# A change to a kernel

A Trainium2 kernel in raw Bass. Each change is traced through the code before it is run; then its result is given, and at the end why.

## The inputs

The reference program's inputs, by name, type and shape:

~~~text
r_dense_features: float32 [2048, 128]
ids: int32 [2048, 26]
tbl_0: float32 [125000, 128]
tbl_1: float32 [1000, 128]
tbl_2: float32 [1250, 128]
tbl_3: float32 [1250, 128]
tbl_4: float32 [12500, 128]
tbl_5: float32 [1250, 128]
tbl_6: float32 [12500, 128]
tbl_7: float32 [1000, 128]
tbl_8: float32 [12500, 128]
tbl_9: float32 [12500, 128]
tbl_10: float32 [1000, 128]
tbl_11: float32 [12500, 128]
tbl_12: float32 [1250, 128]
tbl_13: float32 [12500, 128]
tbl_14: float32 [12500, 128]
tbl_15: float32 [12500, 128]
tbl_16: float32 [1250, 128]
tbl_17: float32 [1000, 128]
tbl_18: float32 [1250, 128]
tbl_19: float32 [1250, 128]
tbl_20: float32 [1000, 128]
tbl_21: float32 [1250, 128]
tbl_22: float32 [1000, 128]
tbl_23: float32 [1250, 128]
tbl_24: float32 [1250, 128]
tbl_25: float32 [1250, 128]
W_top1: float32 [607, 512]
b_top1: float32 [512]
W_top2: float32 [512, 256]
b_top2: float32 [256]
W_top3: float32 [256, 1]
~~~

## The kernel

This version passes the check below.

~~~python
from contextlib import ExitStack
import numpy as np
import concourse.bass as bass
from concourse import mybir
F32 = mybir.dt.float32
F32R = mybir.dt.float32r
F16 = mybir.dt.float16
I32 = mybir.dt.int32
ALU = mybir.AluOpType
ACT = mybir.ActivationFunctionType
BATCH = 2048
D = 128
NF = 26
VOCAB = [125000, 1000, 1250, 1250, 12500, 1250, 12500, 1000, 12500, 12500, 1000, 12500, 1250,
         12500, 12500, 12500, 1250, 1000, 1250, 1250, 1000, 1250, 1000, 1250, 1250, 1250]
NP = 7
PICKED = sorted(range(NF), key=lambda f: (VOCAB[f], f))[:NP]
KR = 125
CHS = [VOCAB[f] // KR for f in PICKED]
assert all(VOCAB[f] % KR == 0 and VOCAB[f] <= 2048 for f in PICKED)
GATHERED = [f for f in range(NF) if f not in PICKED]
NV = NF + 1
VECTORS = [NF] + GATHERED + PICKED
NR = 1 + len(GATHERED)
SLOT = 32
P = 128
TILES = BATCH // P
PAIRS_OF_TILES = TILES // 2
H1, H2 = 512, 256
M1, M2 = H1 // P, H2 // P
SHIFTS = NV // 2
NPAIR = NV * SHIFTS
KT = 3
ROWS = NV // KT
KP = ROWS * SHIFTS
WIDE = NV + SHIFTS
GROUP = 4
NG = (NR + GROUP - 1) // GROUP
GROUPS = [list(range(g * GROUP, min(g * GROUP + GROUP, NR))) for g in range(NG)]
GATHERS = [sum(s > 0 for s in slots) for slots in GROUPS]
LOOK = [list(range(k, min(k + 2, NP))) for k in range(0, NP, 2)]
LOOKS = len(LOOK)
LOOK_CH = max(sum(CHS[k] for k in ks) for ks in LOOK)
HOTS = 2
assert LOOKS % HOTS == 0
TBANKS = 3
STAGES = [[[("turn", 0), ("turn", 1)],
           [("turn", 2), ("turn", 3)],
           [("turn", 4)]],
          [[("look", 0), ("turn", 0)],
           [("turn", 1), ("turn", 2)],
           [("look", 1), ("turn", 3), ("look", 2), ("look", 3), ("turn", 4)]]]
LAST_STAGES = [[("turn", 0)], [("turn", 1), ("turn", 2)], [("turn", 3)], [("turn", 4)]]
PASSAGE = [(q, kind, g) for q in range(2) for stage in STAGES[q] for kind, g in stage]
BANK = {x: n % TBANKS for n, x in enumerate(PASSAGE)}
SPREAD_AT = {(0, "turn", 3): 0, (1, "turn", 0): 2, (1, "look", 2): 3}
SPREAD_IN_PRODUCTS = 1
GRAM_BANKS = 2
QUADS = 4
PER_QUAD = P // QUADS
PER_BANK = PER_QUAD // GRAM_BANKS
def pair_rows():
    rows = []
    for i in range(NV):
        for t in range(1, SHIFTS + 1):
            a, b = sorted((VECTORS[i], VECTORS[(i + t) % NV]))
            if b == NF:
                rows.append(D + a)
            else:
                rows.append(D + NF + a * NF - a * (a + 1) // 2 + b - a - 1)
    return rows
def build(nc, dense, ids, ids_picked, tables, w1_pairs, w1_dense, b1, w2, b2, w3, out):
    with ExitStack() as ctx:
        def sb(name, shape, dt=F32):
            return ctx.enter_context(nc.sbuf_tensor(name, shape, dt))
        def sem(name):
            return ctx.enter_context(nc.semaphore(name))
        ident = sb("ident", [P, P])
        w1p = sb("w1p", [KP, KT, H1])
        w1d = sb("w1d", [D, 2, H1])
        w1x = sb("w1x", [D, H1])
        w2s = sb("w2s", [P, M1, H2])
        w3s = sb("w3s", [P, M2])
        b1s = sb("b1s", [P, M1])
        b2s = sb("b2s", [P, M2])
        idx = [sb(f"idx{q}", [P, NF], I32) for q in range(2)]
        rows = [sb(f"rows{q}", [P, NR, D]) for q in range(2)]
        emb = [sb(f"emb{q}", [D, P, SLOT]) for q in range(2)]
        xT = [sb(f"xT{q}", [D, P]) for q in range(2)]
        raw = [sb(f"raw{j}", [KR, max(CHS), D]) for j in range(2)]
        high = [sb(f"high{k}", [KR, CHS[k], D], F32R) for k in range(NP)]
        low = [sb(f"low{k}", [KR, CHS[k], D], F32R) for k in range(NP)]
        row_i = {ch: sb(f"row_i{ch}", [KR, ch], I32) for ch in sorted(set(CHS))}
        row_f = {ch: sb(f"row_f{ch}", [KR, ch]) for ch in sorted(set(CHS))}
        ids_int = sb("ids_int", [P, TILES * NP], I32)
        ids_h = sb("ids_h", [P, 2 * NP], F16)
        ident_h = sb("ident_h", [P, P], F16)
        hot = [sb(f"hot{r}", [KR, LOOK_CH, 2 * P], F32R) for r in range(HOTS)]
        side = sb("side", [D, NP, P])
        gram = sb("gram", [P, SLOT, WIDE])
        packed = sb("packed", [P, NPAIR])
        feat = sb("feat", [KP, KT, P])
        h1 = sb("h1", [P, M1, P])
        h2 = sb("h2", [P, M2, P])
        y_sb = sb("y_sb", [1, P])
        psT = [ctx.enter_context(nc.psum_tensor(f"psT{b}", [P, GROUP, P], F32)) for b in range(TBANKS)]
        psG = ctx.enter_context(nc.psum_tensor("psG", [P, GRAM_BANKS, 512], F32))
        psI = ctx.enter_context(nc.psum_tensor("psI", [P, 2, 2 * P], F32))
        psH1 = ctx.enter_context(nc.psum_tensor("psH1", [P, M1, P], F32))
        psF = ctx.enter_context(nc.psum_tensor("psF", [P, 4, P], F32))
        psH2 = psF
        psY = psF[0:1, KT, :]
        consts_loaded = sem("consts_loaded")
        picks_loaded = sem("picks_loaded")
        ident_zeroed = sem("ident_zeroed")
        ident_ready = sem("ident_ready")
        pads_zeroed = sem("pads_zeroed")
        w1x_ready = sem("w1x_ready")
        ids_loaded = [sem(f"ids_loaded{q}") for q in range(2)]
        dense_loaded = [sem(f"dense_loaded{q}") for q in range(2)]
        gathered = [[sem(f"gathered{q}_{g}") for g in range(NG)] for q in range(2)]
        raw_loaded = [sem(f"raw_loaded{j}") for j in range(2)]
        high_ready = sem("high_ready")
        low_ready = sem("low_ready")
        ident_h_ready = sem("ident_h_ready")
        rows_numbered = sem("rows_numbered")
        row_f_ready = sem("row_f_ready")
        ids_h_ready = sem("ids_h_ready")
        ids_spread = sem("ids_spread")
        hot_ready = sem("hot_ready")
        looked_up = sem("looked_up")
        transposed = sem("transposed")
        turn_moved = sem("turn_moved")
        look_moved = sem("look_moved")
        placed = sem("placed")
        gram_done = sem("gram_done")
        gram_turned = sem("gram_turned")
        packed_ready = sem("packed_ready")
        feat_turned = sem("feat_turned")
        feat_ready = sem("feat_ready")
        l1_done = sem("l1_done")
        h1_ready = sem("h1_ready")
        l2_done = sem("l2_done")
        h2_ready = sem("h2_ready")
        l3_done = sem("l3_done")
        y_copied = sem("y_copied")
        y_stored = sem("y_stored")
        N_CONSTS = 6
        def moved(pair, x):
            q, kind, g = x
            if kind == "look":
                return look_moved, LOOKS * pair + (LOOKS + g + 1)
            return turn_moved, 2 * NG * pair + (NG * q + g + 1)
        def previous(pair, x, looks):
            first = [(1, "look", g) for g in range(LOOKS)]
            past = PASSAGE if not isinstance(pair, int) or pair > 0 else first
            now = [y for y in PASSAGE if looks or y[1] == "turn"]
            now = now[:now.index(x)]
            for these, which in ((now, pair), (past, pair - 1)):
                for y in reversed(these):
                    if BANK[y] == BANK[x]:
                        return moved(which, y)
            return None
        def before(pair, q):
            return (pair, 0) if q else (pair - 1, 1)
        block = ctx.enter_context(nc.Block())
        @block.sync
        def _(sp):
            def load(pair, q, fresh):
                if not fresh:
                    sp.wait_ge(transposed, 2 * NG * pair + (NG * q - NG))
                at = bass.ds((2 * pair + q) * P, P)
                sp.dma_start(idx[q][:, :], ids[at, :]).then_inc(ids_loaded[q], 16)
                sp.dma_start(rows[q][:, 0, :], dense[at, :]).then_inc(dense_loaded[q], 16)
            sp.dma_start(ids_int[:, :], ids_picked).then_inc(picks_loaded, 16)
            load(0, 0, True)
            for k, f in enumerate(PICKED):
                if k == 2:
                    load(0, 1, True)
                if k >= 2:
                    sp.wait_ge(low_ready, k - 1)
                sp.dma_start(raw[k % 2][:, 0:CHS[k], :], tables[f].rearrange("(p c) d -> p c d", c=CHS[k])).then_inc(raw_loaded[k % 2], 16)
            sp.dma_start(w1d[:, :, :], w1_dense).then_inc(consts_loaded, 16)
            sp.dma_start(w1p[:, :, :], w1_pairs).then_inc(consts_loaded, 16)
            sp.dma_start(b1s[:, :], b1).then_inc(consts_loaded, 16)
            sp.dma_start(w2s[:, :, :], w2).then_inc(consts_loaded, 16)
            sp.dma_start(b2s[:, :], b2).then_inc(consts_loaded, 16)
            sp.dma_start(w3s[:, :], w3).then_inc(consts_loaded, 16)
            with sp.Fori(1, PAIRS_OF_TILES) as pair:
                load(pair, 0, False)
                load(pair, 1, False)
        @block.gpsimd
        def _(pool):
            nc.gpsimd.memset(ident[:, :], 0.0).then_inc(ident_zeroed, 1)
            pool.wait_ge(ident_zeroed, 1)
            nc.gpsimd.affine_select(out=ident[:, :], in_=ident[:, :], compare_op=ALU.not_equal, fill=1.0,
                                    base=0, pattern=[[-1, P]], channel_multiplier=1).then_inc(ident_ready, 1)
            for ch in row_i:
                nc.gpsimd.iota(row_i[ch][:, :], pattern=[[1, ch]], base=0, channel_multiplier=ch).then_inc(rows_numbered, 1)
            freed = pool.alloc_register("freed")
            def gather(pair, q, fresh):
                pool.wait_ge(ids_loaded[q], 16 * pair + 16)
                for g, slots in enumerate(GROUPS):
                    if not fresh:
                        pool.wait_ge(transposed, freed)
                        pool.reg_add(freed, freed, 1)
                    for s in slots:
                        if s > 0:
                            f = VECTORS[s]
                            pool.indirect_dma_start(
                                out=rows[q][:, s, :], out_offset=None, in_=tables[f],
                                in_offset=bass.IndirectOffsetOnAxis(ap=idx[q][:, f:f + 1], axis=0),
                            ).then_inc(gathered[q][g], 16)
            gather(0, 0, True)
            gather(0, 1, True)
            pool.reg_mov(freed, 1)
            with pool.Fori(1, PAIRS_OF_TILES) as pair:
                gather(pair, 0, False)
                gather(pair, 1, False)
        @block.scalar
        def _(act):
            def emb_free(pair, q):
                act.wait_ge(gram_done, 2 * pair + (q - 1))
            def move_look(pair, g, fresh):
                bank = psT[BANK[1, "look", g]][:, :, :].rearrange("d (s t) b -> d t s b", t=2)
                act.wait_ge(looked_up, LOOKS * pair + (g + 1))
                if not fresh:
                    emb_free(pair, 0)
                    act.wait_ge(placed, pair)
                ks = LOOK[g]
                nc.scalar.copy(emb[0][:, :, NR + ks[0]:NR + ks[-1] + 1],
                               bank[:, 0, 0:len(ks), :].rearrange("d s b -> d b s"))
                nc.scalar.copy(side[:, ks[0]:ks[-1] + 1, :], bank[:, 1, 0:len(ks), :]).then_inc(look_moved, 1)
            def move_turn(pair, q, g, fresh):
                bank = psT[BANK[q, "turn", g]]
                act.wait_ge(transposed, 2 * NG * pair + (NG * q + g + 1))
                if not fresh:
                    emb_free(pair, q)
                slots = GROUPS[g]
                last = nc.scalar.copy(emb[q][:, :, slots[0]:slots[-1] + 1],
                                      bank[:, 0:len(slots), :].rearrange("d s b -> d b s"))
                if g == 0:
                    if not fresh:
                        act.wait_ge(l1_done, 2 * pair + (q - 1))
                    last = nc.scalar.copy(xT[q][:, :], bank[:, 0, :])
                last.then_inc(turn_moved, 1)
            def fill(pair, q, stage, fresh, looks):
                for kind, g in stage:
                    if kind == "turn":
                        move_turn(pair, q, g, fresh)
                    elif looks:
                        move_look(pair + 1, g, False)
            def take_features(pair, q):
                act.wait_ge(feat_turned, 2 * pair + (q + 1))
                act.wait_ge(l1_done, 2 * pair + q)
                nc.scalar.copy(feat[:, :, :], psF[0:KP, 0:KT, :]).then_inc(feat_ready, 1)
            def hidden1(pair, q):
                act.wait_ge(l1_done, 2 * pair + (q + 1))
                act.wait_ge(l2_done, 2 * pair + q)
                for m in range(M1):
                    nc.scalar.activation(h1[:, m, :], psH1[:, m, :], ACT.Relu,
                                         bias=b1s[:, m:m + 1]).then_inc(h1_ready, 1)
            def hidden2(pair, q):
                act.wait_ge(l2_done, 2 * pair + (q + 1))
                act.wait_ge(l3_done, 2 * pair + q)
                for m in range(M2):
                    nc.scalar.activation(h2[:, m, :], psH2[:, m, :], ACT.Relu,
                                         bias=b2s[:, m:m + 1]).then_inc(h2_ready, 1)
            def results(pair, q, pairs_before):
                act.wait_ge(l3_done, 2 * pair + (q + 1))
                if q == 1 or not isinstance(pairs_before, int) or pairs_before > 0:
                    act.wait_ge(y_stored, 32 * pair + 16 * q)
                nc.scalar.copy(y_sb[:, :], psY).then_inc(y_copied, 1)
                act.wait_ge(y_copied, 2 * pair + (q + 1))
                act.dma_start(out[:, bass.ds((2 * pair + q) * P, P)], y_sb[:, :]).then_inc(y_stored, 16)
            def step(pair, q, fresh, looks):
                fill(pair, q, STAGES[q][0], fresh, looks)
                if not fresh:
                    hidden2(pair - 1, q)
                fill(pair, q, STAGES[q][1], fresh, looks)
                if not fresh:
                    results(pair - 1, q, pair - 1)
                fill(pair, q, STAGES[q][2], fresh, looks)
                if not fresh or q == 1:
                    take_features(*before(pair, q))
                    hidden1(*before(pair, q))
            for k in range(NP):
                act.wait_ge(raw_loaded[k % 2], 16 * (k // 2 + 1))
                nc.scalar.copy(high[k][:, :, :], raw[k % 2][:, 0:CHS[k], :]).then_inc(high_ready, 1)
                if k >= 3 and k % 2 == 1:
                    move_look(0, (k - 3) // 2, True)
            for g in range((NP - 2) // 2, LOOKS):
                move_look(0, g, True)
            step(0, 0, True, True)
            step(0, 1, True, True)
            step(1, 0, False, True)
            step(1, 1, False, True)
            with act.Fori(2, PAIRS_OF_TILES - 1) as pair:
                step(pair, 0, False, True)
                step(pair, 1, False, True)
            final = PAIRS_OF_TILES - 1
            step(final, 0, False, False)
            fill(final, 1, LAST_STAGES[0], False, False)
            hidden2(final - 1, 1)
            results(final - 1, 1, final - 1)
            fill(final, 1, LAST_STAGES[1], False, False)
            take_features(final, 0)
            fill(final, 1, LAST_STAGES[2], False, False)
            hidden1(final, 0)
            fill(final, 1, LAST_STAGES[3], False, False)
            hidden2(final, 0)
            results(final, 0, final)
            take_features(final, 1)
            hidden1(final, 1)
            hidden2(final, 1)
            results(final, 1, final)
            act.wait_ge(y_stored, 16 * TILES)
        @block.vector
        def _(dve):
            def take_ids(pair, fresh):
                if not fresh:
                    dve.wait_ge(ids_spread, LOOKS * pair)
                nc.vector.tensor_copy(ids_h[:, :], ids_int[:, bass.ds(2 * NP * pair, 2 * NP)]).then_inc(ids_h_ready, 1)
            def mark(pair, g, fresh):
                dve.wait_ge(ids_spread, LOOKS * pair + (g + 1))
                if not fresh or g >= HOTS:
                    dve.wait_ge(looked_up, LOOKS * pair + (g + 1 - HOTS))
                at = 0
                for j, k in enumerate(LOOK[g]):
                    ch = CHS[k]
                    last = nc.vector.tensor_tensor(
                        hot[g % HOTS][:, at:at + ch, :], psI[0:KR, j, :].unsqueeze(1).broadcast_to([KR, ch, 2 * P]),
                        row_f[ch][:, :].unsqueeze(2).broadcast_to([KR, ch, 2 * P]), ALU.is_equal)
                    at += ch
                last.then_inc(hot_ready, 1)
            def place(pair, fresh):
                dve.wait_ge(look_moved, LOOKS * pair + LOOKS)
                if not fresh:
                    dve.wait_ge(gram_done, 2 * pair)
                nc.vector.tensor_copy(emb[1][:, :, NR:NR + NP],
                                      side[:, :, :].rearrange("d s b -> d b s")).then_inc(placed, 1)
            def turn_gram(pair, q):
                dve.wait_ge(gram_done, 2 * pair + (q + 1))
                dve.wait_ge(packed_ready, 2 * pair + q)
                for lo, n in ((0, NV), (NV, SHIFTS)):
                    src = psG[:, :, 0:PER_BANK * NV].rearrange("p k (g j) -> p j k g", j=NV)[:, 0:n, :, :]
                    dst = gram[:, :, lo:lo + n].rearrange("p i j -> p j i")
                    nc.vector.transpose(dst, src).then_inc(gram_turned, 1)
                dve.wait_ge(gram_turned, 4 * pair + (2 * q + 2))
                dve.wait_ge(feat_turned, 2 * pair + q)
                src = gram[:, :, :].rearrange("p i j -> p (i j)")[:, 1:NV * (WIDE + 1) + 1]
                src = src.rearrange("p (i j) -> p i j", j=WIDE + 1)[:, :, 0:SHIFTS]
                dst = packed[:, :].rearrange("p (i t) -> p i t", t=SHIFTS)
                nc.vector.tensor_copy(dst, src).then_inc(packed_ready, 1)
            for q in range(2):
                nc.vector.memset(emb[q][:, :, NV:SLOT], 0.0).then_inc(pads_zeroed, 1)
            dve.wait_ge(ident_ready, 1)
            nc.vector.tensor_copy(ident_h[:, :], ident[:, :]).then_inc(ident_h_ready, 1)
            dve.wait_ge(rows_numbered, len(row_i))
            for ch in row_i:
                nc.vector.tensor_copy(row_f[ch][:, :], row_i[ch][:, :]).then_inc(row_f_ready, 1)
            dve.wait_ge(row_f_ready, len(row_i))
            dve.wait_ge(picks_loaded, 16)
            take_ids(0, True)
            for g in range(LOOKS):
                mark(0, g, True)
                for k in LOOK[g]:
                    dve.wait_ge(high_ready, k + 1)
                    nc.vector.tensor_tensor(low[k][:, :, :], raw[k % 2][:, 0:CHS[k], :],
                                            high[k][:, :, :].bitcast(F32), ALU.subtract).then_inc(low_ready, 1)
            def step(pair, q, fresh, looks):
                if q == 0:
                    place(pair, fresh)
                if looks and q == 0:
                    take_ids(pair + 1, False)
                for x in PASSAGE:
                    if looks and x[0] == q and x in SPREAD_AT:
                        mark(pair + 1, SPREAD_AT[x], False)
                if looks and q == 0:
                    mark(pair + 1, SPREAD_IN_PRODUCTS, False)
                turn_gram(pair, q)
            step(0, 0, True, True)
            dve.wait_ge(consts_loaded, 16 * N_CONSTS)
            nc.vector.tensor_tensor(w1x[:, :], w1d[:, 0, :], w1d[:, 1, :], ALU.add).then_inc(w1x_ready, 1)
            step(0, 1, True, True)
            with dve.Fori(1, PAIRS_OF_TILES - 1) as pair:
                step(pair, 0, False, True)
                step(pair, 1, False, True)
            step(PAIRS_OF_TILES - 1, 0, False, False)
            step(PAIRS_OF_TILES - 1, 1, False, False)
        @block.tensor
        def _(pe):
            def spread(pair, g, fresh):
                if g == 0:
                    pe.wait_ge(ids_h_ready, pair + 1)
                if not fresh or g > 0:
                    pe.wait_ge(hot_ready, LOOKS * pair + g)
                for j, k in enumerate(LOOK[g]):
                    for t in range(2):
                        at = NP * t + k
                        last = nc.tensor.matmul(psI[0:KR, j, t * P:(t + 1) * P],
                                                ids_h[:, at:at + 1].broadcast_to([P, KR]),
                                                ident_h[:, :], start=True, stop=True)
                last.then_inc(ids_spread, 1)
            def look(pair, g, fresh):
                pe.wait_ge(hot_ready, LOOKS * pair + (g + 1))
                at = 0
                for j, k in enumerate(LOOK[g]):
                    if fresh:
                        pe.wait_ge(low_ready, k + 1)
                    parts = [(part, c) for part in (high[k], low[k]) for c in range(CHS[k])]
                    for m, (part, c) in enumerate(parts):
                        last = nc.tensor.matmul(psT[BANK[1, "look", g]][:, 2 * j:2 * j + 2, :], part[:, c, :],
                                                hot[g % HOTS][:, at + c, :],
                                                start=(m == 0), stop=(m == len(parts) - 1))
                    at += CHS[k]
                last.then_inc(looked_up, 1)
            def turn(pair, q, g):
                pe.wait_ge(gathered[q][g], (16 * GATHERS[g]) * pair + 16 * GATHERS[g])
                if g == 0:
                    pe.wait_ge(dense_loaded[q], 16 * pair + 16)
                for j, s in enumerate(GROUPS[g]):
                    last = nc.tensor.transpose(psT[BANK[q, "turn", g]][:, j, :], rows[q][:, s, :], ident[:, :])
                last.then_inc(transposed, 1)
            def pass_on(pair, q, stage, looks):
                for kind, g in stage:
                    x = (q, kind, g)
                    if looks and x in SPREAD_AT:
                        spread(pair + 1, SPREAD_AT[x], False)
                    if (kind == "turn" or looks) and previous(pair, x, looks) is not None:
                        pe.wait_ge(*previous(pair, x, looks))
                    if kind == "turn":
                        turn(pair, q, g)
                    elif looks:
                        look(pair + 1, g, False)
            def products(pair, q, bank):
                if bank == 0:
                    pe.wait_ge(*moved(pair, (q, "turn", NG - 1)))
                    if q == 0:
                        pe.wait_ge(look_moved, LOOKS * pair + LOOKS)
                    else:
                        pe.wait_ge(placed, pair + 1)
                    pe.wait_ge(gram_turned, 4 * pair + 2 * q)
                for g in range(PER_BANK):
                    for c in range(QUADS):
                        b = c * PER_QUAD + bank * PER_BANK + g
                        last = nc.tensor.matmul(
                            psG[c * SLOT:(c + 1) * SLOT, bank, g * NV:(g + 1) * NV],
                            emb[q][:, b, :], emb[q][:, b, 0:NV], start=True, stop=True)
                if bank == GRAM_BANKS - 1:
                    last.then_inc(gram_done, 1)
            def turn_features(pair, q):
                pe.wait_ge(packed_ready, 2 * pair + (q + 1))
                pe.wait_ge(y_copied, 2 * pair + q)
                for k in range(KT):
                    last = nc.tensor.transpose(psF[0:KP, k, :], packed[:, k * KP:(k + 1) * KP], ident[:, :])
                last.then_inc(feat_turned, 1)
            def layer1_dense(pair, q):
                pe.wait_ge(h1_ready, (2 * M1) * pair + M1 * q)
                for m in range(M1):
                    nc.tensor.matmul(psH1[:, m, :], w1x[:, m * P:(m + 1) * P], xT[q][:, :],
                                     start=(m == 0), stop=False)
            def layer1(pair, q):
                pe.wait_ge(feat_ready, 2 * pair + (q + 1))
                for m in range(M1):
                    for k in range(KT):
                        last = nc.tensor.matmul(psH1[:, m, :], w1p[:, k, m * P:(m + 1) * P], feat[:, k, :],
                                                start=False, stop=(m == M1 - 1 and k == KT - 1))
                last.then_inc(l1_done, 1)
            def layer2(pair, q):
                for m in range(M2):
                    for k in range(M1):
                        if m == 0:
                            pe.wait_ge(h1_ready, (2 * M1) * pair + (M1 * q + (k + 1)))
                        last = nc.tensor.matmul(psH2[:, m, :], w2s[:, k, m * P:(m + 1) * P], h1[:, k, :],
                                                start=(k == 0), stop=(k == M1 - 1))
                last.then_inc(l2_done, 1)
            def layer3(pair, q):
                pe.wait_ge(h2_ready, (2 * M2) * pair + (M2 * q + M2))
                for k in range(M2):
                    last = nc.tensor.matmul(psY, w3s[:, k:k + 1], h2[:, k, :],
                                            start=(k == 0), stop=(k == M2 - 1))
                last.then_inc(l3_done, 1)
            def step(pair, q, fresh, looks):
                pass_on(pair, q, STAGES[q][0], looks)
                if not fresh:
                    layer2(pair - 1, q)
                pass_on(pair, q, STAGES[q][1], looks)
                if not fresh:
                    layer3(pair - 1, q)
                pass_on(pair, q, STAGES[q][2], looks)
                if fresh and q == 1:
                    pe.wait_ge(consts_loaded, 16 * N_CONSTS)
                    pe.wait_ge(w1x_ready, 1)
                if not fresh or q == 1:
                    layer1_dense(*before(pair, q))
                    turn_features(*before(pair, q))
                products(pair, q, 0)
                if not fresh or q == 1:
                    layer1(*before(pair, q))
                if looks and q == 0:
                    spread(pair + 1, SPREAD_IN_PRODUCTS, False)
                products(pair, q, 1)
            pe.wait_ge(ident_h_ready, 1)
            spread(0, 0, True)
            for g in range(LOOKS):
                if g < LOOKS - 1:
                    spread(0, g + 1, True)
                shared = [h for h in range(g) if BANK[1, "look", h] == BANK[1, "look", g]]
                if shared:
                    pe.wait_ge(look_moved, shared[-1] + 1)
                look(0, g, True)
            pe.wait_ge(pads_zeroed, 2)
            step(0, 0, True, True)
            step(0, 1, True, True)
            with pe.Fori(1, PAIRS_OF_TILES - 1) as pair:
                step(pair, 0, False, True)
                step(pair, 1, False, True)
            final = PAIRS_OF_TILES - 1
            step(final, 0, False, False)
            pass_on(final, 1, LAST_STAGES[0], False)
            layer2(final - 1, 1)
            layer3(final - 1, 1)
            pass_on(final, 1, LAST_STAGES[1], False)
            layer1_dense(final, 0)
            turn_features(final, 0)
            pass_on(final, 1, LAST_STAGES[2], False)
            layer1(final, 0)
            pass_on(final, 1, LAST_STAGES[3], False)
            layer2(final, 0)
            products(final, 1, 0)
            layer3(final, 0)
            products(final, 1, 1)
            layer1_dense(final, 1)
            turn_features(final, 1)
            layer1(final, 1)
            layer2(final, 1)
            layer3(final, 1)
def kernel(**inputs):
    from concourse import bacc
    from concourse.bass_utils import run_bass_kernel_spmd
    w1 = np.asarray(inputs["W_top1"])
    w2 = np.asarray(inputs["W_top2"])
    w3 = np.asarray(inputs["W_top3"])
    arrays = {
        "dense": np.asarray(inputs["r_dense_features"]),
        "ids": np.asarray(inputs["ids"]),
        "w1_pairs": w1[pair_rows()].reshape(KT, KP, H1).transpose(1, 0, 2),
        "w1_dense": np.stack([w1[:D], w1[-D:]], axis=1),
        "b1": np.asarray(inputs["b_top1"]).reshape(M1, P).T,
        "w2": w2.reshape(M1, P, H2).transpose(1, 0, 2),
        "b2": np.asarray(inputs["b_top2"]).reshape(M2, P).T,
        "w3": w3.reshape(M2, P).T,
    }
    arrays["ids_picked"] = arrays["ids"][:, PICKED].reshape(TILES, P, NP).transpose(1, 0, 2).reshape(P, -1)
    for f in range(NF):
        arrays[f"tbl_{f}"] = np.asarray(inputs[f"tbl_{f}"])
    arrays = {k: np.ascontiguousarray(v) for k, v in arrays.items()}
    nc = bacc.Bacc("TRN2", target_bir_lowering=False, num_devices=1)
    arg = {k: nc.dram_tensor(k, v.shape, mybir.dt.from_np(v.dtype), kind="ExternalInput").ap()
           for k, v in arrays.items()}
    out = nc.dram_tensor("y", [1, BATCH], F32, kind="ExternalOutput").ap()
    build(nc, arg["dense"], arg["ids"], arg["ids_picked"], [arg[f"tbl_{f}"] for f in range(NF)], arg["w1_pairs"],
          arg["w1_dense"], arg["b1"], arg["w2"], arg["b2"], arg["w3"], out)
    r = run_bass_kernel_spmd(nc, [arrays], core_ids=[0])
    return r.results[0]["y"].reshape(BATCH, 1)
~~~

## The check

Each version is built for the chip and then run in the instruction-level simulator with its race detector on. The run must end, and the outputs must be finite and agree with the reference within bounds. A version can fail by a data race, a semaphore race, a deadlock, NaN or inf, wrong values, a read of memory that it has not written, or a refusal by the build. The simulator fills memory that was never written with NaN and refuses most reads of bytes that still belong to an earlier tile. The race detector takes semaphore waits and drains, with what follows from them, as order. Queue order serves between TensorE's matmuls and transposes, except in the row-tile case below; on another engine it does not order a compute instruction's write after an earlier compute instruction's read, whatever the distance. It also counts as data races, when nothing orders them, two engines on one PSUM bank and 32-partition quadrant, reads included; two matmuls from different row tiles of one tiling mode into one bank and quadrant; and two Pool instructions in which different Q7 cores both read or both write the same 16 partitions, the cores being counted from each operand's start partition. A wait on an engine's compute instruction covers its earlier compute instructions. Most reads of SBUF or PSUM bytes last written under another tensor's name are refused, padding included.

## Change 1, to the kernel above

~~~diff
--- before.py
+++ after.py
@@ -51,6 +51,10 @@
            [("turn", 1), ("turn", 2)],
            [("look", 1), ("turn", 3), ("look", 2), ("look", 3), ("turn", 4)]]]
 LAST_STAGES = [[("turn", 0)], [("turn", 1), ("turn", 2)], [("turn", 3)], [("turn", 4)]]
+FIRST = [("look", 0), ("turn", 0), ("turn", 1), ("look", 1), ("turn", 2), ("look", 2), ("look", 3),
+         ("turn", 3), ("turn", 4)]
+SPLIT_BEFORE = {("look", 0): [0, 1, 2, 3], ("turn", 0): [4], ("look", 1): [5], ("look", 2): [6]}
+RAWS = 3
 PASSAGE = [(q, kind, g) for q in range(2) for stage in STAGES[q] for kind, g in stage]
 BANK = {x: n % TBANKS for n, x in enumerate(PASSAGE)}
 SPREAD_AT = {(0, "turn", 3): 0, (1, "turn", 0): 2, (1, "look", 2): 3}
@@ -87,7 +91,7 @@
         rows = [sb(f"rows{q}", [P, NR, D]) for q in range(2)]
         emb = [sb(f"emb{q}", [D, P, SLOT]) for q in range(2)]
         xT = [sb(f"xT{q}", [D, P]) for q in range(2)]
-        raw = [sb(f"raw{j}", [KR, max(CHS), D]) for j in range(2)]
+        raw = [sb(f"raw{j}", [KR, max(CHS), D]) for j in range(RAWS)]
         high = [sb(f"high{k}", [KR, CHS[k], D], F32R) for k in range(NP)]
         low = [sb(f"low{k}", [KR, CHS[k], D], F32R) for k in range(NP)]
         row_i = {ch: sb(f"row_i{ch}", [KR, ch], I32) for ch in sorted(set(CHS))}
@@ -119,7 +123,7 @@
         ids_loaded = [sem(f"ids_loaded{q}") for q in range(2)]
         dense_loaded = [sem(f"dense_loaded{q}") for q in range(2)]
         gathered = [[sem(f"gathered{q}_{g}") for g in range(NG)] for q in range(2)]
-        raw_loaded = [sem(f"raw_loaded{j}") for j in range(2)]
+        raw_loaded = [sem(f"raw_loaded{j}") for j in range(RAWS)]
         high_ready = sem("high_ready")
         low_ready = sem("low_ready")
         ident_h_ready = sem("ident_h_ready")
@@ -152,14 +156,18 @@
                 return look_moved, LOOKS * pair + (LOOKS + g + 1)
             return turn_moved, 2 * NG * pair + (NG * q + g + 1)
         def previous(pair, x, looks):
-            first = [(1, "look", g) for g in range(LOOKS)]
-            past = PASSAGE if not isinstance(pair, int) or pair > 0 else first
-            now = [y for y in PASSAGE if looks or y[1] == "turn"]
-            now = now[:now.index(x)]
-            for these, which in ((now, pair), (past, pair - 1)):
-                for y in reversed(these):
-                    if BANK[y] == BANK[x]:
-                        return moved(which, y)
+            if isinstance(pair, int) and pair == 0:
+                history = [((1, "look", g), -1) if kind == "look" else ((0, "turn", g), 0)
+                           for kind, g in FIRST]
+                if x[0] == 1:
+                    history += [(y, 0) for y in PASSAGE if y[0] == 1]
+            else:
+                history = [(y, pair - 1) for y in PASSAGE]
+                history += [(y, pair) for y in PASSAGE if looks or y[1] == "turn"]
+            at = max(n for n, (y, _) in enumerate(history) if y == x)
+            for y, which in reversed(history[:at]):
+                if BANK[y] == BANK[x]:
+                    return moved(which, y)
             return None
         def before(pair, q):
             return (pair, 0) if q else (pair - 1, 1)
@@ -177,9 +185,9 @@
             for k, f in enumerate(PICKED):
                 if k == 2:
                     load(0, 1, True)
-                if k >= 2:
-                    sp.wait_ge(low_ready, k - 1)
-                sp.dma_start(raw[k % 2][:, 0:CHS[k], :], tables[f].rearrange("(p c) d -> p c d", c=CHS[k])).then_inc(raw_loaded[k % 2], 16)
+                if k >= RAWS:
+                    sp.wait_ge(low_ready, k + 1 - RAWS)
+                sp.dma_start(raw[k % RAWS][:, 0:CHS[k], :], tables[f].rearrange("(p c) d -> p c d", c=CHS[k])).then_inc(raw_loaded[k % RAWS], 16)
             sp.dma_start(w1d[:, :, :], w1_dense).then_inc(consts_loaded, 16)
             sp.dma_start(w1p[:, :, :], w1_pairs).then_inc(consts_loaded, 16)
             sp.dma_start(b1s[:, :], b1).then_inc(consts_loaded, 16)
@@ -284,14 +292,14 @@
                 if not fresh or q == 1:
                     take_features(*before(pair, q))
                     hidden1(*before(pair, q))
-            for k in range(NP):
-                act.wait_ge(raw_loaded[k % 2], 16 * (k // 2 + 1))
-                nc.scalar.copy(high[k][:, :, :], raw[k % 2][:, 0:CHS[k], :]).then_inc(high_ready, 1)
-                if k >= 3 and k % 2 == 1:
-                    move_look(0, (k - 3) // 2, True)
-            for g in range((NP - 2) // 2, LOOKS):
-                move_look(0, g, True)
-            step(0, 0, True, True)
+            for kind, g in FIRST:
+                for k in SPLIT_BEFORE.get((kind, g), []):
+                    act.wait_ge(raw_loaded[k % RAWS], 16 * (k // RAWS + 1))
+                    nc.scalar.copy(high[k][:, :, :], raw[k % RAWS][:, 0:CHS[k], :]).then_inc(high_ready, 1)
+                if kind == "look":
+                    move_look(0, g, True)
+                else:
+                    move_turn(0, 0, g, True)
             step(0, 1, True, True)
             step(1, 0, False, True)
             step(1, 1, False, True)
@@ -302,10 +310,10 @@
             step(final, 0, False, False)
             fill(final, 1, LAST_STAGES[0], False, False)
             hidden2(final - 1, 1)
+            fill(final, 1, LAST_STAGES[1], False, False)
             results(final - 1, 1, final - 1)
-            fill(final, 1, LAST_STAGES[1], False, False)
+            fill(final, 1, LAST_STAGES[2], False, False)
             take_features(final, 0)
-            fill(final, 1, LAST_STAGES[2], False, False)
             hidden1(final, 0)
             fill(final, 1, LAST_STAGES[3], False, False)
             hidden2(final, 0)
@@ -366,7 +374,7 @@
                 mark(0, g, True)
                 for k in LOOK[g]:
                     dve.wait_ge(high_ready, k + 1)
-                    nc.vector.tensor_tensor(low[k][:, :, :], raw[k % 2][:, 0:CHS[k], :],
+                    nc.vector.tensor_tensor(low[k][:, :, :], raw[k % RAWS][:, 0:CHS[k], :],
                                             high[k][:, :, :].bitcast(F32), ALU.subtract).then_inc(low_ready, 1)
             def step(pair, q, fresh, looks):
                 if q == 0:
@@ -503,15 +511,21 @@
                 products(pair, q, 1)
             pe.wait_ge(ident_h_ready, 1)
             spread(0, 0, True)
-            for g in range(LOOKS):
-                if g < LOOKS - 1:
+            for kind, g in FIRST:
+                if kind == "look" and g < LOOKS - 1:
                     spread(0, g + 1, True)
-                shared = [h for h in range(g) if BANK[1, "look", h] == BANK[1, "look", g]]
-                if shared:
-                    pe.wait_ge(look_moved, shared[-1] + 1)
-                look(0, g, True)
+                x = (1 if kind == "look" else 0, kind, g)
+                if previous(0, x, False) is not None:
+                    pe.wait_ge(*previous(0, x, False))
+                if kind == "look":
+                    look(0, g, True)
+                else:
+                    turn(0, 0, g)
+            spread(1, 0, False)
             pe.wait_ge(pads_zeroed, 2)
-            step(0, 0, True, True)
+            products(0, 0, 0)
+            spread(1, 1, False)
+            products(0, 0, 1)
             step(0, 1, True, True)
             with pe.Fori(1, PAIRS_OF_TILES - 1) as pair:
                 step(pair, 0, False, True)
@@ -520,11 +534,11 @@
             step(final, 0, False, False)
             pass_on(final, 1, LAST_STAGES[0], False)
             layer2(final - 1, 1)
+            pass_on(final, 1, LAST_STAGES[1], False)
             layer3(final - 1, 1)
-            pass_on(final, 1, LAST_STAGES[1], False)
+            pass_on(final, 1, LAST_STAGES[2], False)
+            turn_features(final, 0)
             layer1_dense(final, 0)
-            turn_features(final, 0)
-            pass_on(final, 1, LAST_STAGES[2], False)
             layer1(final, 0)
             pass_on(final, 1, LAST_STAGES[3], False)
             layer2(final, 0)
~~~

### Trace

1. Hunks in the diff's order.
- Constants: `FIRST`, `SPLIT_BEFORE`, `RAWS = 3`.
- `raw`: a third buffer in SBUF. `raw_loaded`: a third semaphore.
- `previous`: rewritten as a list `history`; it yields the `look_moved` or `turn_moved` wait before a write to a `psT` bank.
- `sp`: table loads cycle over three `raw` buffers and wait on `low_ready`.
- `act` prologue: splits, `move_look` and `move_turn` in the order of `FIRST`, replacing `step(0, 0, True, True)`.
- `act` tail: `results(final - 1, 1)` after `LAST_STAGES[1]`, `take_features(final, 0)` after `LAST_STAGES[2]`.
- `dve`: `raw[k % RAWS]`.
- `pe` prologue: looks and turns in the order of `FIRST`, with waits from `previous(0, x, False)`; then `spread(1, 0)`, `products`, `spread(1, 1)`, `products`.
- `pe` tail: `layer3`, `turn_features` and `layer1_dense` move.

2. Space. `PICKED` holds six tables of 1000 rows and one of 1250, so `CHS` is 8 six times and then 10. One `raw` buffer takes 10 * 128 * 4 = 5120 bytes per partition. The large tensors are `rows` 20480, `emb` 32768, `raw` 15360, `high` and `low` 59392, and `hot` 32768; with the remaining ones the total is about 195,000 bytes. The Trainium skill's SBUF page gives about 208 KiB usable, so about 17 KiB is left. PSUM is unchanged at eight banks. Space is no problem.

3. The `raw` ring. For k = 0, 1, 2 there is no wait. For k = 3, `sp.wait_ge(low_ready, k + 1 - RAWS)` waits for 1, that is, for the subtraction of table 0 out of `raw[0]`. That subtraction itself waited `high_ready` 1, so ACT's read of `raw[0]` is also over. For k = 6 the wait is 4, which covers table 3 in `raw[0]`. ACT waits `16 * (k // RAWS + 1)`: for k = 3 that is 32 on `raw_loaded[0]`, and for k = 6 it is 48. Two loads on one semaphore are never in flight together, since the later waits for a subtraction that follows the earlier one's landing. DVE reads `raw` only after `high_ready` k + 1, which follows the landing. This closes at `low_ready`.

4. Banks. `PASSAGE` numbers fourteen entries. Passage 0: turns 0 to 4 get banks 0, 1, 2, 0, 1. Passage 1: look 0 gets 2, turn 0 gets 0, turn 1 gets 1, turn 2 gets 2, look 1 gets 0, turn 3 gets 1, look 2 gets 2, look 3 gets 0, turn 4 gets 1. Hence `FIRST` uses banks: look 0 in 2, turn 0 in 0, turn 1 in 1, look 1 in 0, turn 2 in 2, look 2 in 2, look 3 in 0, turn 3 in 0, turn 4 in 1. Correct waits inside the prologue would be none for look 0, turn 0 and turn 1, then turn 0's move for look 1, look 0's move for turn 2, and so on. Does `previous` give these?

5. First trip of the PE loop: `kind, g = "look", 0`. `spread(0, 1, True)` is issued, then `x = (1 if kind == "look" else 0, kind, g)` gives `(1, "look", 0)`. In `previous(0, x, False)` the test `isinstance(pair, int) and pair == 0` holds. `history` gets nine entries, indices 0 to 8, with look 0 at index 0 tagged -1.
Next comes `if x[0] == 1: history += [(y, 0) for y in PASSAGE if y[0] == 1]`. Here `x[0]` is 1, because looks carry a 1 in their tuple. Indices 9 to 17 are appended, and index 9 is again `(1, "look", 0)`, now tagged 0. The argument `looks` is not consulted in this branch.

6. Which of the two is taken? `at = max(n for n, (y, _) in enumerate(history) if y == x)` compares only `y`, so indices 0 and 9 both match and `at` is 9. The search runs backwards from index 8 for bank 2: turn 4 (1), turn 3 (0), look 3 (0), look 2 (2). It stops at `((1, "look", 2), -1)`. `moved(-1, (1, "look", 2))` returns `look_moved, LOOKS * pair + (LOOKS + g + 1)` = 4 * -1 + 4 + 2 + 1 = 3.
The result is not None, so `pe.wait_ge(*previous(0, x, False))` emits a wait for `look_moved >= 3` ahead of `look(0, 0, True)`.

7. Can `look_moved` reach 3 without that look? Its only increment is in `move_look`: `nc.scalar.copy(side[...]...).then_inc(look_moved, 1)`, preceded by `act.wait_ge(looked_up, LOOKS * pair + (g + 1))`. In ACT's loop over `FIRST` the first entry is look 0, so ACT copies tables 0 to 3 and then waits `looked_up >= 1`. `looked_up` is incremented only by `last.then_inc(looked_up, 1)` in PE's `look`, which stands behind the wait of step 6. PE waits on ACT and ACT on PE: a cycle with no other source of either count.

8. Could the appended entries be the intended ones for this call, with the earlier ones filtered elsewhere? In `step(0, 1, True, True)` the call `previous(0, (1, "look", 0), True)` does mean index 9, and there `look_moved >= 3` is right. The prologue calls with the same pair and the same tuple and differs only in `looks=False`, which the branch ignores. The two uses are indistinguishable to the function, so the prologue gets the later use's wait.

9. What runs before the stop? DVE does `take_ids(0)`, `mark(0, 0)` after `ids_spread` 1, and the subtractions for tables 0 and 1. PE's `spread(0, 1, True)` waits `hot_ready >= 1`, so its write of the `psI` bank follows DVE's read of it. `mark(0, 1)` waits `ids_spread` 2 and writes `hot[1]`; the subtractions for 2 and 3 follow. `mark(0, 2)` then waits `ids_spread` 3, which PE never issues. SP's loads through k = 6 need `low_ready` 4, which is met, and the constants load. Pool's gathers fill `rows` and `gathered`, with `pool.wait_ge(ids_loaded[q], ...)` before them; its loop then waits `transposed >= 1`, never met. Every access in this stretch is ordered by the quoted waits, so no race precedes the hang.

10. The later hunks, briefly. In the tail, PE's `layer3(final - 1, 1)` moves behind `LAST_STAGES[1]` and ACT's `results` moves likewise; ACT's moves of that stage do not depend on `layer3`. `turn_features(final, 0)` waits `y_copied`, supplied by those results, and ACT's `take_features` follows `fill` of `LAST_STAGES[2]`, matching PE. `layer1_dense` waits `h1_ready` and touches `psH1`, a bank separate from `psF`. After `FIRST`, `spread(1, 0, False)` waits `ids_h_ready` 2 and `hot_ready` 4; DVE's `place(0)` needs `look_moved` 4, supplied earlier in the order. These would close if the prologue could be passed.

11. Weighing. No race, space or operand fault was found ahead of the prologue's wait. The wait for `look_moved >= 3` before the first look is fixed when the kernel is traced and cannot be met on any schedule. The forecast is a deadlock: PE held before `look(0, 0, True)`, ACT held in `move_look(0, 0, True)`, and the other engines following.

Verdict before the run: it deadlocks (chance of passing: 2 in 100).

### Result

The version deadlocked.

~~~text
DeadlockException: Deadlock detected!
simulate(): machine quiescent with 17 timeline(s) still parked — deadlock:
  core 0 I-251: parked on SemWait { wait: SyncWait { sync_type: semaphore, id: 106, ant_name: Some("ids_loaded0"), wait_mode: sem_ge_reg, wait_value: None, wait_reg: Some("Pool_tmp_248") }, receive_overhead_ns: 8 }
  core 0 I-2746: parked on SemWait { wait: SyncWait { sync_type: semaphore, id: 132, ant_name: Some("transposed"), wait_mode: sem_ge_reg, wait_value: None, wait_reg: Some("SP_tmp_81") }, receive_overhead_ns: 0 }
  core 0 I-399: parked on SemWait { wait: SyncWait { sync_type: semaphore, id: 131, ant_name: Some("looked_up"), wait_mode: sem_ge_imm, wait_value: Some(1), wait_reg: None }, receive_overhead_ns: 8 }
[cut]
~~~

## Trying a fix

Steps 5 to 8 found this fault. The message, cut after three entries, parks I-399 on `looked_up` with value 1: ACT in `move_look(0, 0, True)`. PE's `look_moved` wait for 3 is likely in the cut part. The appended passage-1 entries must require `looks`, which the prologue passes False.

~~~diff
--- before.py
+++ after.py
@@ -160,5 +160,5 @@
                 history = [((1, "look", g), -1) if kind == "look" else ((0, "turn", g), 0)
                            for kind, g in FIRST]
-                if x[0] == 1:
+                if x[0] == 1 and looks:
                     history += [(y, 0) for y in PASSAGE if y[0] == 1]
             else:
~~~

Prologue waits become: none for look 0, turn 0 and turn 1; turn_moved 1 for look 1; look_moved 1 for turn 2; turn_moved 3 for look 2; look_moved 2 and 4 for look 3 and turn 3; turn_moved 2 for turn 4. ACT supplies each in its own order. Calls from `step(0, 1, True, True)` keep the long history. The risk is a hidden fault in the reordered tail, whose counts also close on recounting. Chance of passing: 92 in 100.

The patched version passed the check.

The run confirms that no wait in the patched version is left unmet and that the checker finds no race; it was not run on a chip. The patch cures the fault and gives up no part of the change. The `at` line, matching the tag as well as the tuple, was another place to mend. That PE's own wait stood in the cut part was a guess at left-out lines. The `raw` ring and the tail were not tested alone.

## Why change 1 failed

A semaphore rises only where an instruction increments it, so a wait placed ahead of the instruction that must first let its counter rise can never end. The rule is the code's own. Before the change, PE's prologue loop over the looks did not call `previous`: its `shared` list held only looks earlier than `g`, so the first look got no wait. A chip would hang too (not run): the Trainium skill's page on debugging hangs lists an unsatisfiable set of semaphore waits as a cause.

The trace in hindsight. The forecast of a deadlock was right. Steps 5 to 7 decided it. Step 9 is false in "its loop then waits `transposed >= 1`, never met". The loop's `gather(pair, 0, False)` first waits for `ids_loaded[0]` at 16 * 1 + 16 = 32, and SP would start that load only after its own wait for `transposed` >= 5. The message shows Pool parked on `ids_loaded0` and SP on `transposed`. The first run reported the hang and no race ahead of it, in line with step 11. The passing result of the patched version agrees with steps 3 and 10, on the `raw` ring and the tail.

To carry over. When a helper derives a semaphore wait by searching a history for a tuple, run it for each call site with its arguments, and check that the same tuple cannot match another use than the one meant.
